# A change to a kernel

A Trainium2 kernel in raw Bass. Each change is traced through the code before it is run; then its result is given, and at the end why.

## The kernel

This version passes the check below. Parts that the changes do not touch are left out, as marked.

~~~python
from contextlib import ExitStack
import concourse.bass as bass
from concourse import mybir
P = 128
F32 = mybir.dt.float32
F32R = mybir.dt.float32r
BF16 = mybir.dt.bfloat16
I32 = mybir.dt.int32
ALU = mybir.AluOpType
ACT = mybir.ActivationFunctionType
AX = mybir.AxisListType
NUM_HEADS = 16
# ... lines 13 to 15 left out
DMA = 16
def build(nc, x, ctxT, wqT, bq, wkT, bk, wvT, bv, woT, bo, gwT, wupT, wdnT, sgT, suT, sdT, out):
    B, S, D = x.shape
# ... lines 19 to 21 left out
    NG = H // HG
    HH = P // DK
    C = D // P
    QT = S // P
    N = B * S
    T = N // P
    E = gwT.shape[1]
    HALF = sgT.shape[1]
    M = HALF // P
    TOP_K = 2
    NT = (TOP_K * N + E * (P - 1)) // P
    NT += 1 - NT % 2
# ... lines 34 to 39 stand in the diff
    ROWS = DK * len(Q_PART)
    assert S == 512 and D == 256 and H == 2 * HH and ROWS == 96
    with ExitStack() as ctx:
        def sb(name, shape, dt=F32):
            return ctx.enter_context(nc.sbuf_tensor(name, shape, dt))
# ... lines 45 to 56 stand in the diff
        gw = sb("gate_w", [P, C, E])
        ident = sb("ident", [P, P])
        identb = sb("identb", [P, P], BF16)
        maskb = sb("maskb", [P, P], BF16)
        beforeb = sb("beforeb", [P, P], BF16)
        onesb = sb("onesb", [P, P], BF16)
        expert_of = sb("expert_of", [P, NT], I32)
        token_of = sb("token_of", [P, NT], I32)
        weight_of = sb("weight_of", [P, NT])
        stats = sb("stats", [P, T, 6])
        st_a = sb("st_a", [P, T])
        st_c = sb("st_c", [P, T])
        mean = sb("mean", [P, T])
        rstd = sb("rstd", [P, T])
        std = sb("std", [P, T])
        credit = sb("credit", [P, 2])
        KB = 256
        REGION = 140 * KB
# ... lines 75 to 83 stand in the diff
        wup_hi = sb("wup_hi", [P, C, E * 2 * HALF], F32R)
        with nc.sbuf_tensor("wup", [P, C, E * 2 * HALF], F32) as wup:
            pass
        wup_lo = sb("wup_lo", [P, C, E * 2 * HALF], F32R)
        region, size, used = [attention], [REGION], [0]
        def part(words):
            lo = used[0]
            used[0] += words
            assert used[0] <= size[0], used[0] / KB
            return region[0][:, lo:lo + words]
        def parts_of(tensor, words):
            region[0], size[0], used[0] = tensor, words, 0
# ... lines 96 to 123 left out
        zeros = part(D)
        xs = [attn, attnT.rearrange("p c (k d) -> p (c k) d", d=D)]
        parts_of(moe, MOE)
        xn2 = part(T * D).rearrange("p (t d) -> p t d", t=T)
        xn2T = part(C * N).rearrange("p (c n) -> p c n", c=C)
        sg = part(M * S).rearrange("p (m n) -> p m n", m=M)
# ... lines 130 to 140 stand in the diff
        lg, io, io8, oh1, oh2, ra, rb, rslot = (te() for _ in range(8))
        selb = part(TE // 2).bitcast(BF16).rearrange("p (t e) -> p t e", e=E)
        m1, m2, i1, i2, dl, ex, sm = (part(T) for _ in range(7))
        k128 = part(E * T).rearrange("p (e k) -> p e k", e=E)
        upto = part(E * E).rearrange("p (a b) -> p a b", a=E)
        tot, tiles_of, ends, base = (part(E) for _ in range(4))
        ee = part(E * E).rearrange("p (a b) -> p a b", a=E)
        tio = part(NT * E).rearrange("p (t e) -> p t e", e=E)
# ... lines 149 to 153 left out
        slot_hi = part(NJ).bitcast(I32).rearrange("p (k t) -> p k t", k=TOP_K)
        slot_lo = part(NJ).rearrange("p (k t) -> p k t", k=TOP_K)
        own_lo = part(NJ).rearrange("p (k t) -> p k t", k=TOP_K)
        wts = part(NJ).rearrange("p (k t) -> p k t", k=TOP_K)
        wrem = part(NJ).rearrange("p (k t) -> p k t", k=TOP_K)
        wpart = part(3 * NJ // 2).bitcast(BF16).rearrange("p (i k t) -> p i k t", i=3, k=TOP_K)
        io_slot = part(P // 2).bitcast(BF16)
        io_tile = part(NT)
        row_of = part(NJ).rearrange("p (k t) -> p k t", k=TOP_K)
        io_p = part(1)
        io_np = part(1)
        in_tile = part(NJ * NT // 2).bitcast(BF16).rearrange("p (j t) -> p j t", j=NJ)
        at_slot = part(NJ * P // 2).bitcast(BF16).rearrange("p (j i) -> p j i", j=NJ)
        at_tile = part(NJ * NCOL * NT // 2).bitcast(BF16).rearrange("p (j c t) -> p j c t", j=NJ, c=NCOL)
        ld_x = [sem(f"ld_x{b}") for b in range(B)]
# ... lines 169 to 175 stand in the diff
            ("val_ready", "part1_ready", "rem_ready", "part2_ready", "parts_ready"))
        rows_in = [sem("rows_in0"), sem("rows_in1")]
        mpart_step, mparts_ready, max_in = (sem(n) for n in
            ("mpart_step", "mparts_ready", "max_in"))
        bo_added = sem("bo_added")
        pv_full, pv_free = sem("pv_full"), sem("pv_free")
        a_full, a_free, b_full, b_free = sem("a_full"), sem("a_free"), sem("b_full"), sem("b_free")
        p_masked, rc_ready, pool_turns = sem("p_masked"), sem("rc_ready"), sem("pool_turns")
        lt_full, lt_read, lg_read, logits_full, route, d_ready, ex_ready, sel_ready = (sem(n) for n in
            ("lt_full", "lt_read", "lg_read", "logits_full", "route", "d_ready", "ex_ready", "sel_ready"))
        rank_full, rank_read = sem("rank_full"), sem("rank_read")
# ... lines 187 to 194 stand in the diff
        stored = sem("stored")
        def heads_in_pair(k):
            return max(2, min(HG, 1024 // ((k + 1) * P)) & ~1)
# ... lines 198 to 224 left out
        assert A_PER % 2 == 0 and B_PER % 3 == 0 and B_SLOT % 3 == 0
        def bank(par):
            return Bk[:, (par - B) % 3, :]
# ... lines 228 to 234 stand in the diff
        block = ctx.enter_context(nc.Block())
        @block.sync
        def _(sp):
            x_t = x.rearrange("b (k p) d -> b p k d", p=P)
            def load_x(b):
                sp.dma_start(xs_all[:, b * QT:(b + 1) * QT, :], x_t[b]).then_inc(ld_x[b], DMA)
            def load_ctx(b, done):
                sp.dma_start(cT[:, :, b * S:(b + 1) * S],
                             ctxT[b].rearrange("(c p) n -> p c n", p=P)[:, :, 0:S]).then_inc(done, DMA)
            load_x(0)
            sp.dma_start(wk, wkT.rearrange("(c p) n -> p c n", p=P)).then_inc(ld_k, DMA)
            load_ctx(0, ld_k)
            sp.dma_start(wq, wqT.rearrange("(c p) n -> p c n", p=P)).then_inc(ld_q, DMA)
            sp.dma_start(bqc, bq).then_inc(ld_q, DMA)
            sp.dma_start(bkc, bk).then_inc(ld_q, DMA)
            load_x(1)
            sp.dma_start(wv, wvT.rearrange("(c p) n -> p c n", p=P)).then_inc(ld_v, DMA)
            sp.dma_start(bv_bc, bv.partition_broadcast(P)).then_inc(ld_v, DMA)
# ... lines 253 to 256 left out
            sp.dma_start(wo, woT.rearrange("(c p) n -> p c n", p=P)).then_inc(ld_o, DMA)
            sp.dma_start(bo_bc, bo.partition_broadcast(P)).then_inc(ld_o, DMA)
            def stack(half, u):
                for a, (dst, order) in enumerate(((qstack, Q_PART), (kstack, K_PART))):
                    sp.wait_ge(parts_ready, 2 * u + a + 1)
# ... lines 262 to 264 left out
            def max_rows(g, n):
                sp.wait_ge(b_free, n + 1)
                h = g % 2 * HG
                sp.dma_start(qstack[ROWS:ROWS + 3, g // 2, h:h + HG, :], mrows[0:3 * HG, :]).then_inc(max_in, DMA)
# ... lines 269 to 271 left out
            def batch(b, final):
                n_b = B_ATT + b * B_PER
                if not final:
                    sp.wait_ge(a_full, A_PRO + b * A_PER - 1)
# ... lines 276 to 278 left out
                if not final:
                    sp.wait_ge(b_full, n_b + B_SLOT)
                    stack(0, 2 * b + 2)
                max_rows(3, n_b + B_SLOT + MAX_AT)
                if final:
                    for w, w_dram in ((wsg, sgT), (wsu, suT), (wsd, sdT), (gw, gwT)):
                        sp.dma_start(w[:], w_dram.rearrange("(c p) n -> p c n", p=P)).then_inc(ld_moe, DMA)
                else:
                    max_rows(0, n_b + 2 * B_SLOT + MAX_AT)
                    sp.wait_ge(b_full, n_b + 3 * B_SLOT)
                    stack(1, 2 * b + 3)
                    max_rows(1, n_b + 3 * B_SLOT + MAX_AT)
# ... lines 291 to 298 stand in the diff
            batch(B - 1, True)
            def rows_of(dram, b):
                return dram[b * S:(b + 1) * S].rearrange("(k p) d -> p k d", p=P)
            for b in range(B - 1):
                sp.wait_ge(xs_ready, B + b + 1)
                sp.dma_start(rows_of(xn_d, b), xn2[:, b * QT:(b + 1) * QT, :]).then_inc(xn_stored, DMA)
# ... lines 305 to 317 stand in the diff
            g.memset(ident[:], 0.0).then_inc(pads, 1)
            pool.wait_ge(pads, 1)
            g.affine_select(out=ident[:], in_=ident[:], compare_op=ALU.not_equal, fill=1.0, base=0,
# ... lines 321 to 335 left out
            g.memset(zeros, 0.0).then_inc(fills, 1)
            g.memset(vaug, 1.0).then_inc(fills, 1)
            g.memset(credit[:, 0:1], 0.0).then_inc(s_yfree, 1)
# ... lines 339 to 341 left out
            g.tensor_tensor(xs_all[:], xs_all[:],
                            bo_bc.rearrange("p (o d) -> p o d", o=1).to_broadcast([P, T, D]),
                            ALU.add).then_inc(bo_added, 1)
            def pool_turn(signal, count):
                pool.wait_ge(signal, count)
                pool.sem_inc(pool_turns)
            def remainders(u):
                for a in range(2):
                    pool_turn(part1_ready, 2 * u + a + 1)
                    g.tensor_tensor(rem[:, a, :], val[:, a, :], parts[:, a, 0, :], ALU.subtract).then_inc(rem_ready, 1)
            def part3(u):
                for a in range(2):
                    pool_turn(part2_ready, 2 * u + a + 1)
                    g.tensor_tensor(parts[:, a, 2, :], rem[:, a, :], parts[:, a, 1, :],
                                    ALU.subtract).then_inc(parts_ready, 1)
# ... lines 357 to 386 left out
            def count(dst, pattern, base, per_partition):
                g.iota(dst, pattern, base=base, channel_multiplier=per_partition,
                       allow_small_or_imprecise_dtypes=True).then_inc(rconsts, 1)
            count(io_slot, [[1, P]], 0, 0)
            count(io_tile, [[1, NT]], 0, 0)
# ... lines 392 to 417 stand in the diff
            mm, tr = nc.tensor.matmul, nc.tensor.transpose
            def ln_transposes(b):
                pe.wait_ge(xs_ready, b + 1)
                for c in range(C):
                    for j in range(QT):
                        last = tr(Bk[:, 2 * LN_PAIR[b] + c, j * P:(j + 1) * P],
                                  xs[b % 2][:, j, c * P:(c + 1) * P], ident[:])
                last.then_inc(b_full, 1)
            def rowmax_scores(g, j, n, par):
# ... lines 427 to 430 left out
                for i in range(heads):
                    h = g % 2 * HG + h0 + i
                    dst = pair(A, par)[:, i // in_bank, i % in_bank * w:(i % in_bank + 1) * w]
# ... lines 434 to 454 left out
            def probs_v(g, count, k):
                if k == 0:
                    pe.wait_ge(pv_free, count)
                pe.wait_ge(p_masked, count * QT + k + 1)
# ... lines 459 to 504 left out
            def slot(g, count, n_b, par_b, rows=None, projection=None, wait_rows=None,
                     pv=True):
                at = 0
                if projection:
                    projection(*rows)
                    at = 1
                if wait_rows:
                    pe.wait_ge(*wait_rows)
                for kind, j in SLOT:
                    if kind == "R" and rows:
                        rowmax_scores((g + 1) % NG, j, rows[0] + at + j, rows[1] + at + j)
                    elif kind == "PV" and pv:
                        probs_v((g - 1) % NG, count - 1, j)
                    elif kind == "S":
                        if j == 0:
                            pe.wait_ge(max_in, DMA * (count + 1))
                        skip = 1 if rows and j >= MAX_AT else 0
                        scoresT(g, j, n_b + j + skip, par_b + j + skip)
                    elif kind == "MAX" and rows:
                        maxima(n_b + MAX_AT, par_b + MAX_AT, count + 2)
# ... lines 525 to 535 left out
            def logits(b):
                if b == 0:
                    pe.wait_ge(ld_moe, DMA * (4 + M))
# ... lines 539 to 551 left out
            def batch(b, final):
                n_a, par_a = A_PRO + b * A_PER, A_PRO
                n_b, par_b = B_ATT + b * B_PER, B_ATT
                count = b * NG
# ... lines 556 to 561 left out
                for g in range(1, NG):
# ... lines 563 to 565 left out
                    rows = None if final and g == 3 else (n_a, par_a)
                    slot(g, count + g, n_b, par_b, rows, projection, wait_rows)
# ... lines 568 to 581 left out
                pe.wait_ge(pv_free, count + NG)
# ... lines 583 to 621 left out
            def shared_up(b, lo=0, hi=M):
                for m in range(lo, hi):
                    n = b * M + m
                    if n > 1:
                        pe.wait_ge(s_h, n - 1)
                    for w, dst in zip((wsg, wsu), gu[n % 2]):
                        for c in range(C):
                            last = mm(dst, w[:, c, m * P:(m + 1) * P], xn2T[:, c, bass.ds(b * S, S)],
                                      start=c == 0, stop=c == C - 1)
                    last.then_inc(s_up, 1)
            def shared_down(b):
                pe.wait_ge(s_yfree, b + 1)
                for m in range(M):
                    pe.wait_ge(s_h, b * M + m + 1)
                    for j in range(QT):
                        last = mm(Bk[:, 2 + j // 2, (j % 2) * D:(j % 2 + 1) * D], sg[:, m, j * P:(j + 1) * P],
                                  wsd[:, m, :], start=m == 0 and j % 2 == 0, stop=m == M - 1,
                                  skip_group_check=True)
                last.then_inc(s_y, 1)
# ... lines 641 to 653 left out
            for s in range(1, T):
                mm(rank[:, s:T, :], onesb[:], selb[:, 0:T - s, :], start=False, stop=s == T - 1,
                   skip_group_check=True)
            for t in range(T):
                last = mm(Bk[:, 3, 0:E], onesb[:], selb[:, t, :], start=t == 0, stop=t == T - 1)
            last.then_inc(rank_full, 1)
            shared_up(0, 1)
            pe.wait_ge(rank_read, 2)
# ... lines 662 to 678 stand in the diff
            def up(t, a, e):
                pe.wait_ge(e_xTr, t + 1)
                for i in range(2):
                    for c in range(C):
                        cols = bass.ds(e * (2 * HALF) + i * HALF, HALF)
                        dst = A[:, 2 * a + i, 0:HALF]
                        mm(dst, e_xT_hi[:, a, c, :], wup_hi[:, c, cols], start=c == 0, stop=False)
# ... lines 686 to 740 stand in the diff
            def deviations(i, lo, hi):
                act.wait_ge(ln_step, 5 * (i + 1))
                nc.scalar.activation(std[:, lo:hi], st_a[:, lo:hi], ACT.Sqrt).then_inc(std_ready, 1)
            deviations(0, 0, QT)
            def part1(u, n, w):
                if w is not None:
                    act.wait_ge(*w)
                for a in range(2):
                    act.wait_ge(*((val_ready, u + 1), (a_free, n + 1))[a])
                    copy(parts[:, a, 0, :], val[:, a, :]).then_inc(part1_ready, 1)
            def part2(u):
                for a in range(2):
                    act.wait_ge(rem_ready, 2 * u + a + 1)
                    copy(parts[:, a, 1, :], rem[:, a, :]).then_inc(part2_ready, 1)
            def ln_copy(b):
                act.wait_ge(b_full, LN_JOB[b] + 1)
                copy(xnT[:, :, b * S:(b + 1) * S], pair(Bk, LN_PAIR[b])).then_inc(b_free, 1)
# ... lines 758 to 763 left out
            def max_rows(n, par):
                act.wait_ge(b_full, n + 1)
                copy(mrows[0:3 * HG, :], bank(par)[0:3 * HG, :]).then_inc(b_free, 1)
# ... lines 767 to 780 left out
            def ln2_copies(b):
                for c in range(C):
                    n = B_LN2[b] + c
                    act.wait_ge(b_full, n + 1)
                    copy(xn2T[:, c, b * S:(b + 1) * S], bank(n)).then_inc(b_free, 1)
            def p_v(g, count):
                act.wait_ge(pv_full, count + 1)
                copy(oT[:, g, :], pv_bank).then_inc(pv_free, 1)
            def batch(b, final):
                n, par = B_ATT + b * B_PER, B_ATT
                n_a = A_PRO + b * A_PER
                count = b * NG
# ... lines 793 to 820 left out
            def logits_copy(b):
                act.wait_ge(lt_full, b + 1)
                copy(lgT[b], LOGITS_IN[b][0:E, :]).then_inc(lt_read, 1)
# ... lines 824 to 826 left out
            deviations(3, T - QT, T)
            logits_copy(2)
            act.wait_ge(xs_ready, 2 * B)
            nc.scalar.dma_start(xn_d[(B - 1) * S:N].rearrange("(k p) d -> p k d", p=P),
                                xn2[:, (B - 1) * QT:T, :]).then_inc(xn_stored, DMA)
            ln2_copies(3)
            logits_copy(3)
# ... lines 834 to 876 stand in the diff
            def moments(i, lo, hi, seen):
                me, mo, qe, qo = (stats[:, lo:hi, k] for k in (1, 4, 2, 5))
                mean_, a, c = mean[:, lo:hi], st_a[:, lo:hi], st_c[:, lo:hi]
                dve.wait_ge(st_done, seen)
                v.tensor_tensor(mean_, me, mo, ALU.add).then_inc(ln_step, 1)
                v.tensor_tensor(c, qe, qo, ALU.add).then_inc(ln_step, 1)
                v.tensor_tensor(a, me, mo, ALU.subtract).then_inc(ln_step, 1)
                dve.wait_ge(ln_step, 5 * i + 3)
                v.scalar_tensor_tensor(out=a, in0=a, scalar=0.25, in1=a, op0=ALU.mult,
                                       op1=ALU.mult).then_inc(ln_step, 1)
                v.tensor_scalar(mean_, mean_, 0.5, None, ALU.mult).then_inc(mean_done, 1)
                v.tensor_scalar(c, c, 1.0 / D, EPS, ALU.mult, ALU.add).then_inc(mean_done, 1)
                dve.wait_ge(ln_step, 5 * i + 4)
                dve.wait_ge(mean_done, 3 * i + 2)
                v.tensor_tensor(a, a, c, ALU.add).then_inc(ln_step, 1)
# ... lines 892 to 900 left out
            def statistics(b):
                dve.wait_ge(ld_x[b], DMA)
                for j in range(QT):
                    v.bn_stats(stats[:, b * QT + j, :], xs_all[:, b * QT + j, :]).then_inc(st_done, 1)
# ... lines 905 to 910 left out
            def remainders(u):
                for a in range(2):
                    dve.wait_ge(part1_ready, 2 * u + a + 1)
                    v.tensor_tensor(rem[:, a, :], val[:, a, :], parts[:, a, 0, :], ALU.subtract).then_inc(rem_ready, 1)
# ... lines 915 to 927 left out
            def add_v(n, par):
# ... lines 929 to 931 left out
                v.tensor_tensor(vaug[:, :, :, 0:DK], vv, bb, ALU.add).then_inc(a_free, 1)
# ... lines 933 to 939 left out
            def rowmax(j, n, par):
                k, h, heads = R_JOBS[j]
                dve.wait_ge(a_full, n + 1)
                if k:
                    src = pair(A, par)[:, :, 0:heads // 2 * (k + 1) * P].rearrange("p a (h n) -> p a h n",
                                                                                 h=heads // 2)
                    dst = mneg[:, k, h:h + heads].rearrange("p (a h) -> p a h", a=2)
                else:
                    src = pair(A, par)[:, 0, :].rearrange("p (h n) -> p h n", h=HG)
                    dst = mneg[:, k, :]
                v.tensor_reduce(dst, src, AX.X, ALU.max, negate=True).then_inc(a_free, 1)
            def max_parts(n, g_count):
# ... lines 952 to 955 left out
                v.tensor_tensor(mrem, mneg, mparts[:, :, 0, :], ALU.subtract).then_inc(mpart_step, 1)
# ... lines 957 to 959 left out
                v.tensor_tensor(mparts[:, :, 2, :], mrem, mparts[:, :, 1, :], ALU.subtract).then_inc(mparts_ready, 1)
# ... lines 961 to 973 left out
            def batch(b, final):
# ... lines 975 to 990 left out
                for i in range(2):
# ... lines 992 to 996 left out
                    v.tensor_tensor(attn[:, 2 * i:2 * i + 2, :].rearrange("p k (h i) -> p k h i", h=H),
                                    o[:, :, :, 0:DK],
                                    rci.rearrange("p k (h o) -> p k h o", o=1).to_broadcast([P, 2, H, DK]),
                                    ALU.mult).then_inc(a_free, 1)
# ... lines 1001 to 1007 left out
                rows = xs_all[:, bass.ds(b * QT, QT), :]
                v.tensor_tensor(rows, pair(A, par).rearrange("p a (k d) -> p (a k) d", k=2), rows,
                                ALU.add).then_inc(a_free, 1)
                dve.wait_ge(a_free, n + 1)
                for j in range(QT):
                    v.bn_stats(stats[:, bass.ds(b * QT + j, 1), :],
                               xs_all[:, bass.ds(b * QT + j, 1), :]).then_inc(st_done, 1)
# ... lines 1015 to 1023 left out
            def link(ins):
                steps[0] += 1
                ins.then_inc(route, 1)
                dve.wait_ge(route, steps[0])
# ... lines 1028 to 1033 left out
            def shared_h(b, m):
                dve.wait_ge(s_sg, b * M + m + 1)
                up_ = (A[:, 1, :], A[:, 3, :])[(b * M + m) % 2]
                v.tensor_tensor(sg[:, m, :], up_, sg[:, m, :], ALU.mult).then_inc(s_h, 1)
            def shared_y(b):
                dve.wait_ge(s_y, b + 1)
                rows = xs_all[:, bass.ds(b * QT, QT), :]
                v.tensor_tensor(rows, Bk[:, 2:4, :].rearrange("p a (k d) -> p (a k) d", k=2), rows,
                                ALU.add).then_inc(s_yfree, 1)
# ... lines 1043 to 1053 left out
            v.tensor_tensor(dl, m2, m1, ALU.subtract).then_inc(d_ready, 1)
            v.tensor_tensor(selb, oh1, oh2, ALU.add).then_inc(sel_ready, 1)
            shared_h(0, 0)
            dve.wait_ge(rank_full, 1)
            v.tensor_copy(tot, Bk[:, 3, 0:E]).then_inc(rank_read, 1)
# ... lines 1059 to 1075 left out
            v.tensor_copy(expert_of[:], expert_f).then_inc(experts_known, 1)
            for k, oh in enumerate((oh1, oh2)):
                link(v.tensor_tensor(oh, oh, rslot, ALU.mult))
                link(v.tensor_reduce(slotf[:, k, :], oh, AX.X, ALU.add))
            shared_h(0, 1)
            link(v.tensor_scalar(slot_hi, slotf, 1.0 / P, -0.5 + 0.5 / P, ALU.mult, ALU.add))
            link(v.scalar_tensor_tensor(out=slot_lo, in0=slot_hi, scalar=-float(P), in1=slotf,
                                        op0=ALU.mult, op1=ALU.add))
# ... lines 1084 to 1094 stand in the diff
            link(v.reciprocal(wts[:, 0, :], sm))
            link(v.tensor_tensor(wts[:, 1, :], ex, wts[:, 0, :], ALU.mult))
# ... lines 1097 to 1130 stand in the diff
                                e_xT_hi[:, a], ALU.subtract).then_inc(e_xTr, 1)
# ... lines 1132 to 1163 stand in the diff
    import numpy as np
    import concourse.bacc as bacc
    from concourse.bass_utils import run_bass_kernel_spmd
# ... lines 1167 to 1169 left out
    arrays = {
# ... lines 1171 to 1178 left out
        "wdnT": np.transpose(L0_ffn_w_down, (2, 0, 1)).reshape(L0_ffn_w_down.shape[2], -1),
        "sgT": np.transpose(L0_ffn_sg_gate),
        "suT": np.transpose(L0_ffn_sg_up),
# ... lines 1182 to 1188 stand in the diff
    build(nc, *aps.values(), out)
    r = run_bass_kernel_spmd(nc, [{f"in_{k}": a for k, a in arrays.items()}], core_ids=[0])
    return r.results[0]["out"]
~~~

## The check

Each version is built for the chip and then run in the instruction-level simulator with its race detector on. The run must end, and the outputs must be finite and agree with the reference within bounds. A version can fail by a data race, a semaphore race, a deadlock, NaN or inf, wrong values, a read of memory that it has not written, or a refusal by the build. The simulator fills memory that was never written with NaN and refuses most reads of bytes that still belong to an earlier tile.

## Change 1, to the kernel above

~~~diff
--- before.py
+++ after.py
@@ -34,6 +34,9 @@
     assert M == B - 1
     NJ = TOP_K * T
     NCOL = 5
+    NX = 4
+    SUM_OF = [t % 2 for t in range(NT - 3)] + [0, 0, 0]
+    SUMS = [[SUM_OF[:t].count(i) for t in range(NT + 1)] for i in range(2)]
     SCALE = float(DK) ** -0.5
     Q_PART = (0, 0, 1, 1, 0, 2)
     K_PART = (0, 1, 0, 1, 2, 0)
@@ -45,12 +48,14 @@
         def sem(name):
             return ctx.enter_context(nc.semaphore(name))
         xn_d = nc.dram_tensor("normed_rows", (N + P, D), F32, kind="Internal").ap()
-        acc = nc.dram_tensor("sum_rows", (N + P, D), F32, kind="Internal").ap()
+        acc = [nc.dram_tensor(f"sum_rows{i}", (N + P, D), F32, kind="Internal").ap() for i in range(2)]
         A = ctx.enter_context(nc.psum_tensor("set_a", [P, 4, 512], F32))
         Bk = ctx.enter_context(nc.psum_tensor("set_b", [P, 4, 512], F32))
         pv_bank = Bk[:, 3, :]
         xs_all = sb("x_res", [P, T, D])
-        wdn = sb("w_down", [P, M, E * D])
+        with nc.sbuf_tensor("w_down", [P, M, E * D], F32) as wdn:
+            pass
+        wdn_lo = sb("w_down_lo", [P, M, E * D], F32R)
         wsg = sb("w_sg", [P, C, HALF])
         wsu = sb("w_su", [P, C, HALF])
         wsd = sb("w_sd", [P, M, D])
@@ -75,9 +80,13 @@
         with nc.sbuf_tensor("attention", [P, REGION], F32) as attention:
             pass
         MOE = 39 * KB
+        with nc.sbuf_tensor("e_hT_hi", [P, 2, M, P], F32R) as e_hT_hi, \
+                nc.sbuf_tensor("e_hT_lo", [P, 2, M, P], F32R) as e_hT_lo:
+            pass
         moe = sb("moe", [P, MOE])
         e_xT_hi = sb("e_xT_hi", [P, 2, C, P], F32R)
         e_xT_lo = sb("e_xT_lo", [P, 2, C, P], F32R)
+        wdn_hi = sb("w_down_hi", [P, M, E * D], F32R)
         ROUTER = 34 * KB
         with nc.sbuf_tensor("router", [P, ROUTER], F32) as router:
             pass
@@ -130,11 +139,14 @@
         lgT = [sg[0:E, b % M, :] for b in range(B)]
         TE = T * E
         parts_of(moe, C * N)
-        e_x = part(2 * D).rearrange("p (a d) -> p a d", a=2)
+        part(2 * 2 * M * P)
+        e_x = part(NX * D).rearrange("p (a d) -> p a d", a=NX)
         e_sg = part(2 * HALF).rearrange("p (a d) -> p a d", a=2)
         e_h = part(2 * HALF).rearrange("p (a d) -> p a d", a=2)
-        e_hT = part(2 * M * P).rearrange("p (a c n) -> p a c n", a=2, c=M)
-        e_y = part(2 * D).rearrange("p (a d) -> p a d", a=2)
+        e_y = xn2T[:, 0, 0:2 * D].rearrange("p (a d) -> p a d", a=2)
+        parts_of(router, ROUTER)
+        y_sum = [part(T * D).rearrange("p (t d) -> p t d", t=T) for _ in range(2)]
+        parts_of(router, ROUTER)
         parts_of(router, ROUTER)
         def te():
             return part(TE).rearrange("p (t e) -> p t e", e=E)
@@ -169,7 +181,7 @@
         ld_k, ld_q, ld_ctx, ld_v, ld_o, ld_cv, ld_moe, ld_up = (sem(n) for n in
             ("ld_k", "ld_q", "ld_ctx", "ld_v", "ld_o", "ld_cv", "ld_moe", "ld_up"))
         consts, pads, fills, pad_rows = sem("consts"), sem("pads"), sem("fills"), sem("pad_rows")
-        xn_stored, acc_stored = sem("xn_stored"), sem("acc_stored")
+        xn_stored, acc_zeroed = sem("xn_stored"), sem("acc_zeroed")
         st_done, ln_step, std_ready, xs_ready = sem("st_done"), sem("ln_step"), sem("std_ready"), sem("xs_ready")
         mean_done = sem("mean_done")
         val_ready, part1_ready, rem_ready, part2_ready, parts_ready = (sem(n) for n in
@@ -187,8 +199,12 @@
         rconsts, experts_known = sem("rconsts"), sem("experts_known")
         hot_built, hot_full, lists_ready = sem("hot_built"), sem("hot_full"), sem("lists_ready")
         s_up, s_sg, s_h, s_y, s_yfree = (sem(n) for n in ("s_up", "s_sg", "s_h", "s_y", "s_yfree"))
-        e_in = [sem("e_in0"), sem("e_in1")]
-        added = sem("added")
+        e_in = [sem(f"e_in{i}") for i in range(NX)]
+        added = [sem("added0"), sem("added1")]
+        dn_hi, dn_lo, e_hThi, hot_weights = sem("dn_hi"), sem("dn_lo"), sem("e_hThi"), sem("hot_weights")
+        hot_tiles, tiles_built, hot_read = sem("hot_tiles"), sem("tiles_built"), sem("hot_read")
+        y_in = [[sem(f"y_in{i}_{c}") for c in range(B)] for i in range(2)]
+        y_added = sem("y_added")
         up_hi, up_lo, wts_ready, e_xhi = (sem(n) for n in ("up_hi", "up_lo", "wts_ready", "e_xhi"))
         e_xt, e_xTr, e_up, e_sgr, e_hr, e_ht, e_hTr, e_yf, e_yr = (sem(n) for n in
             ("e_xt", "e_xTr", "e_up", "e_sgr", "e_hr", "e_ht", "e_hTr", "e_yf", "e_yr"))
@@ -228,7 +244,6 @@
         def pair(bank_set, n):
             return bank_set[:, n % 2 * 2:n % 2 * 2 + 2, :]
         SPLITS = 8
-        SPLIT_AT = [(), (), range(0, 4), range(4, SPLITS)]
         def piece(w, i):
             cut = C * E * 2 * HALF // SPLITS
             return w[:].rearrange("p c n -> p (c n)")[:, i * cut:(i + 1) * cut]
@@ -291,8 +306,10 @@
                     sp.dma_start(wdn[:, bass.ds(b, 1), :], wdnT[bass.ds(b * P, P)].rearrange("p (o n) -> p o n", o=1)
                                  ).then_inc(ld_moe, DMA)
             sp.wait_ge(fills, 3)
-            for rows in (xn_d, acc):
-                sp.dma_start(rows[N:N + P, :], zeros).then_inc(pad_rows, DMA)
+            sp.dma_start(xn_d[N:N + P, :], zeros).then_inc(pad_rows, DMA)
+            for rows in acc:
+                sp.dma_start(rows[0:N].rearrange("(t p) d -> p t d", p=P),
+                             zeros.rearrange("p (o d) -> p o d", o=1).to_broadcast([P, T, D])).then_inc(acc_zeroed, DMA)
             max_rows(1, B_GRP0 + MAX_AT)
             with sp.Fori(0, B - 1) as b:
                 batch(b, False)
@@ -305,13 +322,11 @@
             sp.wait_ge(a_free, A_ALL)
             for c in range(C):
                 sp.dma_start(wup[:, c, :], wupT[c * P:(c + 1) * P]).then_inc(ld_up, DMA)
-            for b in range(B):
-                sp.wait_ge(s_yfree, b + 2)
-                sp.dma_start(rows_of(acc, b), xs_all[:, b * QT:(b + 1) * QT, :]).then_inc(acc_stored, DMA)
-            sp.wait_ge(added, DMA * NT)
-            sp.dma_start(out.rearrange("b (k p) d -> (b k) (p d)", p=P),
-                         acc[0:N].rearrange("(t p) d -> t (p d)", p=P)).then_inc(stored, DMA)
-            sp.wait_ge(stored, DMA)
+            for i in (1, 0):
+                sp.wait_ge(added[i], DMA * SUMS[i][NT])
+                for b in range(B):
+                    sp.dma_start(y_sum[i][:, b * QT:(b + 1) * QT, :], rows_of(acc[i], b)).then_inc(y_in[i][b], DMA)
+            sp.wait_ge(stored, DMA * 2 * B)
         @block.gpsimd
         def _(pool):
             g = nc.gpsimd
@@ -392,26 +407,43 @@
             count(row_of, [[0, TOP_K], [P, T]], -N, 0)
             count(io_p, [[0, 1]], 0, 1)
             count(io_np, [[0, 1]], N, 1)
-            pool.wait_ge(pad_rows, 2 * DMA)
+            def per_row(col):
+                return col.rearrange("p k (t o) -> p (k t) o", o=1).to_broadcast([P, NJ, NT])
+            pool.wait_ge(hot_tiles, 1)
+            g.tensor_tensor(at_tile[:, :, 0, :], in_tile, per_row(row_of), ALU.mult).then_inc(tiles_built, 1)
+            g.tensor_tensor(at_tile[:, :, 1, :], in_tile, per_row(own_lo), ALU.mult).then_inc(tiles_built, 1)
+            pool.wait_ge(hot_weights, 1)
+            for i in range(3):
+                g.tensor_tensor(at_tile[:, :, 2 + i, :], in_tile, per_row(wpart[:, i]), ALU.mult).then_inc(tiles_built, 1)
+            for m in range(M):
+                pool.wait_ge(dn_hi, m + 1)
+                g.tensor_tensor(wdn_lo[:, m, :], wdn[:, m, :], wdn_hi[:, m, :], ALU.subtract).then_inc(dn_lo, 1)
+            pool.wait_ge(pad_rows, DMA)
+            pool.wait_ge(acc_zeroed, 2 * DMA)
             pool.wait_ge(xn_stored, DMA * B)
             pool.wait_ge(lists_ready, 1)
             def rows_in_tile(t):
-                g.indirect_dma_start(e_x[:, t % 2, :], None, xn_d,
-                                     bass.IndirectOffsetOnAxis(token_of[:, t:t + 1], 0)).then_inc(e_in[t % 2], DMA)
+                g.indirect_dma_start(e_x[:, t % NX, :], None, xn_d,
+                                     bass.IndirectOffsetOnAxis(token_of[:, t:t + 1], 0)).then_inc(e_in[t % NX], DMA)
             def add_rows(t):
-                pool.wait_ge(added, DMA * t)
+                i = SUM_OF[t]
+                if SUMS[i][t]:
+                    pool.wait_ge(added[i], DMA * SUMS[i][t])
                 pool_turn(e_yr, t + 2)
-                g.indirect_dma_start(acc, bass.IndirectOffsetOnAxis(token_of[:, t:t + 1], 0),
-                                     e_y[:, t % 2, :], None, compute_op=ALU.add).then_inc(added, DMA)
-            for t in range(3):
-                if t > 1:
-                    pool_turn(e_xt, t - 1)
+                g.indirect_dma_start(acc[i], bass.IndirectOffsetOnAxis(token_of[:, t:t + 1], 0),
+                                     e_y[:, t % 2, :], None, compute_op=ALU.add).then_inc(added[i], DMA)
+            for t in range(NX):
                 rows_in_tile(t)
-            pool.wait_ge(acc_stored, DMA * B)
+            for i in range(1, SPLITS, 2):
+                pool.wait_ge(up_hi, i + 1)
+                g.tensor_tensor(piece(wup_lo, i), piece(wup, i), piece(wup_hi, i), ALU.subtract).then_inc(up_lo, 1)
+            for t in range(NX, NX + 2):
+                pool_turn(e_xt, t - NX + 1)
+                rows_in_tile(t)
             for t in range(NT):
-                if t + 3 < NT:
-                    pool_turn(e_xt, t + 2)
-                    rows_in_tile(t + 3)
+                if t + NX + 2 < NT:
+                    pool_turn(e_xt, t + 3)
+                    rows_in_tile(t + NX + 2)
                 add_rows(t)
         @block.tensor
         def _(pe):
@@ -662,17 +694,21 @@
             shared_down(0)
             shared_up(1)
             pe.wait_ge(hot_built, 1)
+            pe.wait_ge(tiles_built, NCOL)
             for j in range(NJ):
                 last = mm(Bk[:, 0, 0:NCOL * NT], at_slot[:, j, :],
                           at_tile[:, j, :, :].rearrange("p c t -> p (c t)"), start=j == 0, stop=j == NJ - 1)
             last.then_inc(hot_full, 1)
             shared_down(1)
-            for b in range(2, B):
-                shared_up(b)
-                shared_down(b)
-            def rows_t(a):
+            shared_up(2)
+            shared_down(2)
+            shared_up(3)
+            def rows_t(t, a, x, filled, first=False):
+                pe.wait_ge(e_in[x], DMA * filled)
+                if not first:
+                    pe.wait_ge(e_xTr, t)
                 for c in range(C):
-                    last = tr(Bk[:, 0, c * P:(c + 1) * P], e_x[:, a, c * P:(c + 1) * P], ident[:])
+                    last = tr(Bk[:, 0, c * P:(c + 1) * P], e_x[:, x, c * P:(c + 1) * P], ident[:])
                 last.then_inc(e_xt, 1)
             def expert(t):
                 return pe.value_load(expert_of[0:1, bass.ds(t, 1)], min_val=0, max_val=E - 1)
@@ -686,55 +722,59 @@
                         mm(dst, e_xT_hi[:, a, c, :], wup_lo[:, c, cols], start=False, stop=False)
                         last = mm(dst, e_xT_lo[:, a, c, :], wup_hi[:, c, cols], start=False, stop=c == C - 1)
                 last.then_inc(e_up, 1)
-            def hidden_t(t, a):
+            def hidden_t(t, a, first=False):
                 pe.wait_ge(e_hr, t + 1)
+                if not first:
+                    pe.wait_ge(e_hTr, t)
                 for m in range(M):
                     last = tr(Bk[:, 1, m * P:(m + 1) * P], e_h[:, a, m * P:(m + 1) * P], ident[:])
                 last.then_inc(e_ht, 1)
-            def down(t, a, e, load=None):
+            def down(t, a, e):
                 pe.wait_ge(e_hTr, t + 1)
                 pe.wait_ge(e_yr, t + 1)
+                cols = bass.ds(e * D, D)
+                dst = Bk[:, 2, 0:D]
                 for m in range(M):
-                    last = mm(Bk[:, 2, 0:D], e_hT[:, a, m, :], wdn[:, m, bass.ds(e * D, D)],
-                              start=m == 0, stop=m == M - 1)
-                    if m == 1 and load is not None:
-                        e_next = expert(load)
+                    mm(dst, e_hT_hi[:, a, m, :], wdn_hi[:, m, cols], start=m == 0, stop=False)
+                    mm(dst, e_hT_hi[:, a, m, :], wdn_lo[:, m, cols], start=False, stop=False)
+                    last = mm(dst, e_hT_lo[:, a, m, :], wdn_hi[:, m, cols], start=False, stop=m == M - 1)
                 last.then_inc(e_yf, 1)
-                return e_next if load is not None else None
+            pe.wait_ge(hot_read, 1)
+            for t in range(2):
+                rows_t(t, t, t, 1, t == 0)
+            shared_down(3)
+            pe.wait_ge(experts_known, 1)
+            first = [expert(t) for t in range(3)]
             pe.wait_ge(up_lo, SPLITS)
+            pe.wait_ge(dn_lo, M)
             pe.wait_ge(s_h, B * M)
-            pe.wait_ge(experts_known, 1)
-            pe.wait_ge(e_in[0], DMA)
-            rows_t(0)
-            pe.wait_ge(e_in[1], DMA)
-            pe.wait_ge(e_xTr, 1)
-            rows_t(1)
-            up(0, 0, expert(0))
-            up(1, 1, expert(1))
-            hidden_t(0, 0)
+            up(0, 0, first[0])
+            rows_t(2, 0, 2, 1)
+            up(1, 1, first[1])
+            rows_t(3, 1, 3, 1)
             pe.wait_ge(s_yfree, B + 1)
-            pe.wait_ge(e_in[0], 2 * DMA)
-            rows_t(0)
-            up(2, 0, expert(2))
-            with pe.Fori(0, (NT - 3) // 2) as i:
-                t = 2 * i + 1
-                for a in (1, 0):
-                    pe.wait_ge(e_hTr, t)
-                    hidden_t(t, a)
-                    e_down = expert(t - 1)
-                    pe.wait_ge(e_in[a], DMA * (i + (2 if a else 3)))
-                    rows_t(a)
-                    e_next = down(t - 1, 1 - a, e_down, t + 2)
-                    up(t + 2, a, e_next)
-                    t = t + 1
+            hidden_t(0, 0, True)
+            up(2, 0, first[2])
+            def slot(t, a, x, filled, more=True):
+                e_down = expert(t - 3)
+                if more:
+                    rows_t(t + 1, 1 - a, x, filled)
+                hidden_t(t - 2, a)
+                e_up = expert(t)
+                down(t - 3, 1 - a, e_down)
+                up(t, a, e_up)
+            LOOPS = (NT - 4) // NX
+            with pe.Fori(0, LOOPS) as i:
+                for j in range(NX):
+                    slot(NX * i + 3 + j, (3 + j) % 2, j, i + 2)
+            for t in range(3 + NX * LOOPS, NT):
+                slot(t, t % 2, (t + 1) % NX, (t + 1) // NX + 1, t + 1 < NT)
             e_last = [expert(t) for t in range(NT - 3, NT)]
-            pe.wait_ge(e_hTr, NT - 2)
-            hidden_t(NT - 2, 1)
-            down(NT - 3, 0, e_last[0])
-            pe.wait_ge(e_hTr, NT - 1)
-            hidden_t(NT - 1, 0)
-            down(NT - 2, 1, e_last[1])
-            down(NT - 1, 0, e_last[2])
+            hidden_t(NT - 2, (NT - 2) % 2)
+            down(NT - 3, (NT - 3) % 2, e_last[0])
+            hidden_t(NT - 1, (NT - 1) % 2)
+            down(NT - 2, (NT - 2) % 2, e_last[1])
+            down(NT - 1, (NT - 1) % 2, e_last[2])
         @block.scalar
         def _(act):
             copy = lambda o, i: nc.scalar.activation(o, i, ACT.Copy)
@@ -834,43 +874,60 @@
             act.wait_ge(d_ready, 1)
             nc.scalar.activation(ex, dl, ACT.Exp).then_inc(ex_ready, 1)
             gate = [A[:, 0, :], A[:, 2, :]]
-            def shared_silu(b):
+            def shared_silu(b, m):
+                act.wait_ge(s_up, b * M + m + 1)
+                nc.scalar.activation(sg[:, m, :], gate[(b * M + m) % 2], ACT.Silu).then_inc(s_sg, 1)
+            def hi_parts(pieces):
+                for i in pieces:
+                    copy(piece(wup_hi, i), piece(wup, i)).then_inc(up_hi, 1)
+            for b in range(2):
                 for m in range(M):
-                    act.wait_ge(s_up, b * M + m + 1)
-                    nc.scalar.activation(sg[:, m, :], gate[(b * M + m) % 2], ACT.Silu).then_inc(s_sg, 1)
-            for b in range(B):
-                shared_silu(b)
-                if b == 1:
-                    act.wait_ge(ld_up, DMA * C)
-                    act.wait_ge(lists_ready, 1)
-                for i in SPLIT_AT[b]:
-                    copy(piece(wup_hi, i), piece(wup, i)).then_inc(up_hi, 1)
+                    shared_silu(b, m)
+                    if b == 0:
+                        copy(wdn_hi[:, m, :], wdn[:, m, :]).then_inc(dn_hi, 1)
+            act.wait_ge(ld_up, DMA * C)
+            act.wait_ge(lists_ready, 1)
+            hi_parts(range(0, 2))
+            for m in range(M):
+                shared_silu(2, m)
+                hi_parts(range(2 * m + 2, 2 * m + 4))
+            for m in range(M):
+                shared_silu(3, m)
             def rows_t(t, a):
                 act.wait_ge(e_xt, t + 1)
-                copy(e_xT_hi[:, a], Bk[:, 0, 0:C * P].rearrange("p (c n) -> p c n", c=C)).then_inc(e_xhi, 1)
+                copy(e_xT_hi[:, a], Bk[:, 0, 0:C * P].rearrange("p (c n) -> p c n", c=C)
+                     ).then_inc(e_xhi, 1)
             def silu(t, a):
                 act.wait_ge(e_up, t + 1)
                 nc.scalar.activation(e_sg[:, a, :], A[:, 2 * a, 0:HALF], ACT.Silu).then_inc(e_sgr, 1)
             def hidden_t(t, a):
                 act.wait_ge(e_ht, t + 1)
-                copy(e_hT[:, a], Bk[:, 1, 0:M * P].rearrange("p (c n) -> p c n", c=M)).then_inc(e_hTr, 1)
+                copy(e_hT_hi[:, a], Bk[:, 1, 0:M * P].rearrange("p (c n) -> p c n", c=M)).then_inc(e_hThi, 1)
             rows_t(0, 0)
             rows_t(1, 1)
             silu(0, 0)
+            rows_t(2, 0)
             silu(1, 1)
+            rows_t(3, 1)
             hidden_t(0, 0)
-            rows_t(2, 0)
             silu(2, 0)
-            with act.Fori(0, (NT - 3) // 2) as i:
-                t = 2 * i + 1
-                hidden_t(t, 1)
-                rows_t(t + 2, 1)
-                silu(t + 2, 1)
-                hidden_t(t + 1, 0)
-                rows_t(t + 3, 0)
-                silu(t + 3, 0)
-            hidden_t(NT - 2, 1)
-            hidden_t(NT - 1, 0)
+            def slot(t, a):
+                rows_t(t + 1, 1 - a)
+                hidden_t(t - 2, a)
+                silu(t, a)
+            with act.Fori(0, (NT - 5) // 2) as i:
+                for j in range(2):
+                    slot(2 * i + 3 + j, (3 + j) % 2)
+            slot(NT - 2, (NT - 2) % 2)
+            hidden_t(NT - 3, (NT - 3) % 2)
+            silu(NT - 1, (NT - 1) % 2)
+            hidden_t(NT - 2, (NT - 2) % 2)
+            hidden_t(NT - 1, (NT - 1) % 2)
+            o_t = out.rearrange("b (k p) d -> p (b k) d", p=P)
+            for c in range(2 * B):
+                act.wait_ge(y_added, B + c + 1)
+                two = slice(2 * c, 2 * c + 2)
+                nc.scalar.dma_start(o_t[:, two, :], xs_all[:, two, :]).then_inc(stored, DMA)
         @block.vector
         def _(dve):
             v = nc.vector
@@ -1084,11 +1141,9 @@
             v.tensor_scalar(own_lo, slot_lo, -1.0, io_p, ALU.mult, ALU.add)
             def per_row(col):
                 return col.rearrange("p k (t o) -> p (k t) o", o=1).to_broadcast([P, NJ, NT])
-            link(v.tensor_tensor(in_tile, per_row(slot_hi),
-                                 io_tile.rearrange("p (o t) -> p o t", o=1).to_broadcast([P, NJ, NT]),
-                                 ALU.is_equal))
-            v.tensor_tensor(at_tile[:, :, 0, :], in_tile, per_row(row_of), ALU.mult)
-            v.tensor_tensor(at_tile[:, :, 1, :], in_tile, per_row(own_lo), ALU.mult)
+            v.tensor_tensor(in_tile, per_row(slot_hi),
+                            io_tile.rearrange("p (o t) -> p o t", o=1).to_broadcast([P, NJ, NT]),
+                            ALU.is_equal).then_inc(hot_tiles, 1)
             shared_h(0, 2)
             dve.wait_ge(ex_ready, 1)
             link(v.tensor_scalar(sm, ex, 1.0, None, ALU.add))
@@ -1097,34 +1152,36 @@
             link(v.tensor_copy(wpart[:, 0], wts))
             link(v.tensor_tensor(wrem, wts, wpart[:, 0], ALU.subtract))
             link(v.tensor_copy(wpart[:, 1], wrem))
-            link(v.tensor_tensor(wpart[:, 2], wrem, wpart[:, 1], ALU.subtract))
-            for i in range(3):
-                v.tensor_tensor(at_tile[:, :, 2 + i, :], in_tile, per_row(wpart[:, i]), ALU.mult)
-            shared_y(0)
+            v.tensor_tensor(wpart[:, 2], wrem, wpart[:, 1], ALU.subtract).then_inc(hot_weights, 1)
             def hot_slots(js):
                 for j in js:
                     k, t = divmod(j, T)
                     last = v.tensor_scalar(at_slot[:, j, :], io_slot, slot_lo[:, k, t:t + 1], None, ALU.is_equal)
                 return last
             hot_slots(range(0, T))
+            shared_y(0)
+            hot_slots(range(T, T + T // 2))
             shared_h(1, 0)
-            hot_slots(range(T, NJ)).then_inc(hot_built, 1)
+            hot_slots(range(T + T // 2, NJ)).then_inc(hot_built, 1)
             shared_h(1, 1)
             shared_h(1, 2)
             dve.wait_ge(hot_full, 1)
             lists = Bk[:, 0, 0:NCOL * NT].rearrange("p (c t) -> p t c", c=NCOL)
             link(v.tensor_reduce(tok, lists[:, :, 0:2], AX.X, ALU.add))
-            v.tensor_reduce(weight_of[:], lists[:, :, 2:NCOL], AX.X, ALU.add)
+            v.tensor_reduce(weight_of[:], lists[:, :, 2:NCOL], AX.X, ALU.add).then_inc(hot_read, 1)
             v.tensor_scalar(token_of[:], tok, io_np, None, ALU.add).then_inc(lists_ready, 1)
             shared_y(1)
-            for b in range(2, B):
-                for m in range(M):
-                    shared_h(b, m)
-                shared_y(b)
-                for i in SPLIT_AT[b]:
-                    dve.wait_ge(up_hi, i + 1)
-                    v.tensor_tensor(piece(wup_lo, i), piece(wup, i), piece(wup_hi, i),
-                                    ALU.subtract).then_inc(up_lo, 1)
+            def lo_part(i):
+                dve.wait_ge(up_hi, i + 1)
+                v.tensor_tensor(piece(wup_lo, i), piece(wup, i), piece(wup_hi, i), ALU.subtract).then_inc(up_lo, 1)
+            for m in range(M):
+                shared_h(2, m)
+                lo_part(2 * m)
+            shared_y(2)
+            shared_h(3, 0)
+            lo_part(SPLITS - 2)
+            shared_h(3, 1)
+            shared_h(3, 2)
             def rows_lo(t, a):
                 dve.wait_ge(e_xhi, t + 1)
                 v.tensor_tensor(e_xT_lo[:, a], Bk[:, 0, 0:C * P].rearrange("p (c n) -> p c n", c=C),
@@ -1132,32 +1189,56 @@
             def hidden(t, a):
                 dve.wait_ge(e_sgr, t + 1)
                 v.tensor_tensor(e_h[:, a, :], A[:, 2 * a + 1, 0:HALF], e_sg[:, a, :], ALU.mult).then_inc(e_hr, 1)
-            def result(t, a, wait=True):
-                if wait:
-                    dve.wait_ge(added, DMA * (t - 1))
+            def hidden_lo(t, a):
+                dve.wait_ge(e_hThi, t + 1)
+                v.tensor_tensor(e_hT_lo[:, a], Bk[:, 1, 0:M * P].rearrange("p (c n) -> p c n", c=M),
+                                e_hT_hi[:, a], ALU.subtract).then_inc(e_hTr, 1)
+            def result(t, a, free=None):
+                if free is not None:
+                    dve.wait_ge(*free)
                 dve.wait_ge(e_yf, t + 1)
                 v.tensor_scalar(e_y[:, a, :], Bk[:, 2, 0:D], weight_of[:, bass.ds(t, 1)], None,
                                 ALU.mult).then_inc(e_yr, 1)
+            def freed(t):
+                i = SUM_OF[t - 2]
+                return added[i], DMA * SUMS[i][t - 1]
             rows_lo(0, 0)
             rows_lo(1, 1)
+            shared_y(3)
             hidden(0, 0)
+            rows_lo(2, 0)
             hidden(1, 1)
-            rows_lo(2, 0)
+            rows_lo(3, 1)
+            hidden_lo(0, 0)
             hidden(2, 0)
-            def pair_of_tiles(i, wait):
-                t = 2 * i + 1
-                rows_lo(t + 2, 1)
-                result(t - 1, 0, wait)
-                hidden(t + 2, 1)
-                rows_lo(t + 3, 0)
-                result(t, 1, wait)
-                hidden(t + 3, 0)
-            pair_of_tiles(0, False)
-            with dve.Fori(1, (NT - 3) // 2) as i:
-                pair_of_tiles(i, True)
-            result(NT - 3, 0)
-            result(NT - 2, 1)
-            result(NT - 1, 0)
+            def slot(t, a, free):
+                rows_lo(t + 1, 1 - a)
+                hidden_lo(t - 2, a)
+                result(t - 3, 1 - a, free)
+                hidden(t, a)
+            for t in range(3, 5):
+                slot(t, t % 2, None)
+            with dve.Fori(0, (NT - 7) // 2) as i:
+                for j in range(2):
+                    slot(2 * i + 5 + j, (5 + j) % 2, (added[j], DMA * (i + 1)))
+            t = NT - 2
+            slot(t, t % 2, freed(t - 3))
+            hidden_lo(NT - 3, (NT - 3) % 2)
+            result(NT - 4, (NT - 4) % 2, freed(NT - 4))
+            hidden(NT - 1, (NT - 1) % 2)
+            hidden_lo(NT - 2, (NT - 2) % 2)
+            result(NT - 3, (NT - 3) % 2, freed(NT - 3))
+            hidden_lo(NT - 1, (NT - 1) % 2)
+            result(NT - 2, (NT - 2) % 2, freed(NT - 2))
+            result(NT - 1, (NT - 1) % 2, freed(NT - 1))
+            def add_sum(i, at, ready):
+                dve.wait_ge(*ready)
+                v.tensor_tensor(xs_all[:, at, :], xs_all[:, at, :], y_sum[i][:, at, :], ALU.add).then_inc(y_added, 1)
+            for b in range(B):
+                add_sum(1, slice(b * QT, (b + 1) * QT), (y_in[1][b], DMA))
+            for c in range(2 * B):
+                dve.wait_ge(y_added, c // 2 + 1)
+                add_sum(0, slice(2 * c, 2 * c + 2), (y_in[0][c // 2], DMA))
 def kernel(x, ctx_1024, L0_xattn_Wq, L0_xattn_bq, L0_xattn_Wk, L0_xattn_bk, L0_xattn_Wv, L0_xattn_bv,
            L0_xattn_Wo, L0_xattn_bo, L0_ffn_gate_w, L0_ffn_w_up, L0_ffn_w_down, L0_ffn_sg_gate,
            L0_ffn_sg_up, L0_ffn_sg_down):
@@ -1182,7 +1263,7 @@
         "sdT": np.transpose(L0_ffn_sg_down),
     }
     arrays = {k: np.ascontiguousarray(v) for k, v in arrays.items()}
-    nc = bacc.Bacc("TRN2", target_bir_lowering=False, num_devices=1)
+    nc = bacc.Bacc("TRN2", target_bir_lowering=False, num_devices=1, dynamic_dma_scratch_size=4096)
     aps = {k: nc.dram_tensor(f"in_{k}", a.shape, mybir.dt.from_np(a.dtype), kind="ExternalInput").ap()
            for k, a in arrays.items()}
     out = nc.dram_tensor("out", x.shape, mybir.dt.from_np(np.dtype(x.dtype)), kind="ExternalOutput").ap()
~~~

### Trace

1. The hunks, in order.
   - Constants: NX, SUM_OF and SUMS are added.
   - DRAM: `acc` becomes two tensors.
   - SBUF: `wdn` now shares bytes with `wdn_lo`; `wdn_hi`, `e_hT_hi` and `e_hT_lo` are new; `e_x` gets four slots; `e_y` moves onto `xn2T`; `y_sum` lies on the router region.
   - Semaphores: `acc_zeroed`, `e_in[4]`, `added[2]`, `dn_*`, `hot_*`, `y_in` and `y_added`.
   - SP: `acc` is filled differently, and sums are loaded at the end.
   - Pool: at_tile products, `wdn_lo`, odd `wup_lo` pieces, gathers and scatters.
   - PE: slots, split down product and extra waits.
   - ACT: split copies and output stores.
   - DVE: `hidden_lo`, `freed` and the final sums.
   - Build: the DMA scratch is 4096.

2. Shapes. `assert M == B - 1` and the 512-wide S fit B=4, M=3, HALF=384, N=2048, T=16. E is not printed; E=8 is taken as a working value. NT is then (4096+1016)//128 = 39, already odd.

3. Does SBUF still hold everything?
   - Fixed part: x_res 16384, wdn_lo 24576, three shared weights 9216, and about 2816 of small tensors, giving 52992.
   - Later part: moe 39936, e_xT 4096, wdn_hi 24576, wup_hi and wup_lo 98304, giving 166912.
   - The total is 219904 bytes. The Trainium skill's SBUF page gives 224 KiB less scratch, here 229376-4096 = 225280. It fits by about 5,200 bytes, and the smaller scratch is what makes it fit.

4. Do the overlays line up? `parts_of(moe, C * N)` gives 4096 words: 1536 for the hT pair, 1024 `e_x`, 768 `e_sg`, 768 `e_h`, which is exactly 4096. The hT tensors were opened where `moe` then starts. `e_y` covers `xn2T[:, 0, 0:512]`, batch 0, last needed by `shared_up(0)`; `result(0)` comes far later behind `e_yf`. These hold.

5. Is `wdn_lo` formed safely over `wdn`? ACT copies `wdn_hi` and signals `dn_hi`; Pool waits `dn_hi, m + 1` and subtracts element for element in place; PE waits `dn_lo, M`. The operands are SBUF, which GpSimd may use. The same order guards the odd `wup_lo` pieces through `up_hi`, and the even ones stay on DVE: 0, 2, 4 in the loop and 6 after it, so `up_lo` reaches 8.

6. Does the list path keep its waits? `in_tile` signals `hot_tiles`, weights signal `hot_weights`, Pool makes five products, and PE waits `tiles_built, NCOL`. Bank 0 is reused by `rows_t` only after `hot_read, 1`. The tok reduction precedes that signal on DVE and is followed by `link`, so bank 0 is released properly.

7. Do the expert loops count out? PE: LOOPS = 35//4 = 8, slots 3..34, then 35..38. In the first trip, t=3 reads tile 4 from `e_x` slot 0 with filled 2; at t=35, tile 36 uses slot 0 with filled 10. ACT runs slots 3..36 in 17 trips, then 37 and the tail. DVE runs 3, 4, then 16 trips for 5..36. Every tile gets one of each job, in PE's order.

8. Are scatters counted correctly? SUM_OF alternates for 0..35 and gives 0 for 36..38. Sum 1 gets 18, sum 0 gets 21. `result(2+2i+j)` waits `added[j]` at 16(i+1), the completion of tile 2i+j, which used the same `e_y` half. For t=38, `freed(38)` waits sum 0 at 19, tile 36. Within each sum, `add_rows` waits for the previous one, so two scatters never share a count in flight.

9. What lies in the rows scattered to? The old SP code ran `for rows in (xn_d, acc):` and stored zeros to `rows[N:N + P, :]`. The new code does that for `xn_d` only. For each `acc` it writes `rows[0:N]`, 16 tiles of 128, so rows 2048..2175 of both sums get no write there. Does any scatter go there? `token_of = tok + io_np`, with `io_np` counted from base N plus the partition. An empty slot has tok 0 from the one-hot products, hence row N+p. There are 39*128 = 4992 slots and only 4096 selections, so at least 896 slots are empty.

10. What does such a scatter do? `g.indirect_dma_start(acc[i], ..., compute_op=ALU.add)` has no bounds argument, and the tensor holds N+P rows, so the row is legal. The Trainium skill's DMA page says an accumulate reads its destination and writes it later. The first such access to an `acc[i]` pad row reads bytes never written, NaN here, and NaN + 0 is stored as NaN. No printed line, before or after, gives those rows a value; Pool's `acc_zeroed, 2 * DMA` covers only 0..N-1. Does the NaN reach `out`? `rows_of(acc[i], b)` stops at N, so it stays in the pad rows, on the way rather than in the output.

11. Is loading `y_sum[1]` ordered with the last weight reads? `y_sum` occupies the first 8192 words of the router region, where `wup_hi` begins; half 1 is words 4096..8191. SP waits only for `added[1]` = 288, which ends with tile 35. Tile 35's scatter follows `result(35)`, fed by `down(35)`, which PE issues in slot 38 just before `up(38)`. DVE reaches `result(35)` before `hidden(38)`. So no wait puts `up(38)` before the load. Expert 7 in chunk 0 reads words 5376..6143, inside the half; tile 38's expert is set on unseen lines, though 0, 1, 2, 5 and 6 also overlap. This is a second fault, at the tail of the run.

12. The final additions: sum 1 gives `y_added` 1..4; each of eight sum-0 parts waits c//2+1; ACT waits B+c+1; SP waits eight stores. Those counts match.

13. Ranking. The accumulation onto unwritten pad rows needs no particular schedule and comes with the first padded tile of each sum, well before the end. The overlay race at `y_sum[1]` comes only after tile 35, and depends on the expert of tile 38. The expected first failure is NaN produced on the way in the `acc` pad rows. The doubt is whether NaN confined to rows never read out is reported; if not, the race is next.

Verdict before the run: it produces NaN or inf (chance of passing: 27 in 100).

### Result

The version failed with a data race.

~~~text
RaceCondition: Single-core race (core 0)
WRITE(router) without proper synchronization with prior op READ(wup_hi) which is PE instruction #2500, but this WRITE is only synchronized with PE instructions through #2497. The current op is SDMA packets on HWDGE queue of SP (qSPDynamicHW) engines 0,1,2,3,4,5,6,7,8,9,10,11,12,13,14,15 (#147 on engine 0).
Prior Instruction I-3421 :  PE Matmult out=[dt.float32@set_a_set:[[2048, 128], [1, 384]]] in=[dt.float32r@wup_hi_set:R[PE_tmp_3415][[12288, 128], [1, 384]], dt.float32r@e_xT_lo_set:[[512, 128], [1, 128]]] start_tensor_calc=False stop_tensor_calc=False tile_size=(128, 128) tile_position=(0, 0) 
Current Instruction I-225 :  SP DMACopy out=[dt.float32@router_set+5120:[[8704, 128], [256, 4], [1, 256]]] in=[dt.float32@sum_rows1_set+131072:[[256, 128], [32768, 4], [1, 256]]] queue=qSPDynamicHW mode=Copy oob_is_err=True cce_op=AluOpType.bypass single_packet=False ant_dge_precooked=True  update:S[y_in1_1]+=16
~~~

## Trying a fix

Step 11 found it: I-225 loads `y_sum[1]` for b=1 into router words 5120..6143, ordered after PE #2497, while #2500 in `up(38)` reads `wup_hi`. SP needs all `NT` counts of `e_up`; one wait before both loads covers either half.

~~~diff
--- before.py
+++ after.py
@@ -323,4 +323,5 @@
             for c in range(C):
                 sp.dma_start(wup[:, c, :], wupT[c * P:(c + 1) * P]).then_inc(ld_up, DMA)
+            sp.wait_ge(e_up, NT)
             for i in (1, 0):
                 sp.wait_ge(added[i], DMA * SUMS[i][NT])
~~~

`up` signals `e_up` once per tile on its last matmul, so the count ends at NT and `wup_hi` has then been read for the last time. No `up` depends on this load, so no deadlock arises. The loads of `y_sum[0]` follow too. The remaining risk is the unwritten pad rows of both sums, though their scatters precede the reported load and stay outside `out`, and the final additions, which have not yet run. Chance of passing: 84 in 100.

The patched version passed the check.

The run confirms that the missing order was the only fault the check met; the patched version was not run on a chip. The patch cures it and keeps both sums. It gives up loading sum 1 beside `up(38)`. Placed for sum 1 alone, the wait would do as well, since sum 0's count already follows tile 38. The forecast's "their scatters precede the reported load" is too wide: those of tiles 36 to 38 need not.

## Why change 1 failed

The rule is that a load over shared bytes must be ordered after their last reader, and a completion count does not by itself order what an engine issues after the work that led to it. The count for sum 1 ends with tile 35, while PE's `slot` issues `down(t - 3, ...)` before `up(t, ...)`. Before the change the result went straight from `acc` to `out`, and nothing was loaded over `wup_hi` once it held the weights.

The Trainium skill's architecture page calls unsynchronised concurrent access to the same memory a real hazard, so the values on a chip may be wrong; that was not run.

The trace in hindsight. Step 11 found the real pair, with correct words, count and instruction order. The error is in step 13. Step 10 had itself written that the NaN "stays in the pad rows, on the way rather than in the output", and step 13 still ranked it first, although it named the doubt whether such a NaN is reported. The patched version still writes only `rows[0:N]` of each `acc` and passes, so the pad rows did not fail the check. The printed `rows_of(acc[i], b)` shows that they never reach `out`.

Step 13 also ranked the overlay behind as coming only after tile 35. The order was missing on every schedule, so what the race needed was an overlapping expert in tile 38, not unlucky timing. The size that step 3 gives `wup_hi` and the E=8 of step 2 agree with the printed row length 12288.

To carry over. When a buffer is laid over weights and loaded behind a completion count, name the last tile that the count covers and check in the reader's queue whether a later tile still reads those weights. Rank an unordered overlap above stray values in DRAM rows that, like these pad rows, only accumulating DMAs touch and no printed line carries to the output.
